# A change to a kernel

A Trainium2 kernel in raw Bass. Each change is traced through the code before it is run; then its result is given, and at the end why.

## The reference

~~~python
import numpy as np
import jax
import jax.numpy as jnp
def _softmax(x, axis=-1):
    return jax.nn.softmax(x, axis=axis)
def _gelu(x):
    return jax.nn.gelu(x, approximate=True)
def _silu(x):
    return jax.nn.silu(x)
def _sigmoid(x):
    return jax.nn.sigmoid(x)
def _layernorm(x, axis=-1, eps=1e-05):
    m = jnp.mean(x, axis=axis, keepdims=True)
    v = jnp.var(x, axis=axis, keepdims=True)
    return (x - m) / jnp.sqrt(v + eps)
def _scatter_add(tgt, idx, src, axis=0):
    return tgt.at[idx].add(src)
def _segment_sum(src, seg, n):
    return jax.ops.segment_sum(src, seg, n)
kernel_name = 'mk_rec_standalone_d1_rec_r8_242de6'
def setup_inputs(seed: int=0):
    np.random.seed(seed)
    _w = jnp.asarray
    def _rec_inputs():
        import jax
        import jax.numpy as jnp
        _rk = jax.random.key(seed)
        r_x = -0.000718957 + 1.00057 * jax.random.normal(jax.random.fold_in(_rk, 1), (512, 40, 32), jnp.float32)
        return r_x
    r_x = _rec_inputs()
    def _L0_rec_setup():
        import jax, jax.numpy as jnp
        import numpy as np
        B, F0, D = (256, 40, 32)
        LAYER0, LAYER1 = (128, 128)
        key = jax.random.key(seed)
        k1, k2, k3 = jax.random.split(key, 3)
        x = jax.random.normal(k1, (B, F0, D), dtype=jnp.float32)
        W0 = jax.random.normal(k2, (F0, F0, LAYER0), dtype=jnp.float32) * 0.05
        b0 = jnp.zeros((LAYER0,), dtype=jnp.float32)
        W1 = jax.random.normal(k3, (F0, LAYER0 // 2, LAYER1), dtype=jnp.float32) * 0.05
        b1 = jnp.zeros((LAYER1,), dtype=jnp.float32)
        return {'x': x, 'W0': W0, 'b0': b0, 'W1': W1, 'b1': b1}
    _L0_rec_all = _L0_rec_setup()
    _L0_rec_in = {k: v for k, v in _L0_rec_all.items() if k in ('W0', 'b0', 'W1', 'b1')}
    del _L0_rec_all
    return {'r_x': r_x, 'L0_rec_W0': _L0_rec_in['W0'], 'L0_rec_b0': _L0_rec_in['b0'], 'L0_rec_W1': _L0_rec_in['W1'], 'L0_rec_b1': _L0_rec_in['b1']}
def reference(r_x, L0_rec_W0, L0_rec_b0, L0_rec_W1, L0_rec_b1):
    import jax
    import jax.numpy as jnp
    def _L0_rec_ref(x, W0, b0, W1, b1):
        import jax, jax.numpy as jnp
        import numpy as np
        B, F0, D = (256, 40, 32)
        LAYER0, LAYER1 = (128, 128)
        h0 = jax.nn.relu(jnp.einsum('bid,bjd,ijs->bsd', x, x, W0) + b0[None, :, None])
        half = LAYER0 // 2
        next_hidden, direct0 = (h0[:, :half, :], h0[:, half:, :])
        direct1 = jax.nn.relu(jnp.einsum('bid,bjd,ijs->bsd', x, next_hidden, W1) + b1[None, :, None])
        result = jnp.concatenate([direct0, direct1], axis=1)
        return jnp.sum(result, axis=-1)
    y = _L0_rec_ref(r_x, L0_rec_W0, L0_rec_b0, L0_rec_W1, L0_rec_b1)
    return y
_drawn_inputs = setup_inputs
def setup_inputs(seed=0):
    import zlib
    import numpy as np
    out = dict(_drawn_inputs(seed))
    spreads = {'L0_rec_b0': (0.0, 0.312), 'L0_rec_b1': (0.0, 0.1)}
    factors = {}
    for name, (base, spread) in spreads.items():
        noise = np.random.default_rng([zlib.crc32(name.encode()), seed]).standard_normal(out[name].shape)
        drawn = base * np.exp(spread * noise) if base else spread * noise
        out[name] = jnp.asarray(drawn.astype(out[name].dtype))
    for name, factor in factors.items():
        out[name] = (out[name] * factor).astype(out[name].dtype)
    return out
~~~

## The kernel

This version passes the check below.

~~~python
from contextlib import ExitStack
import numpy as np
import concourse.bass as bass
from concourse import mybir
B, F, D = 512, 40, 32
S0, S1 = 128, 128
HALF = S0 // 2
N = B * D
NC = 512
CHUNKS = N // NC
BC = NC // D
XR = 2 * F
ROT = 128 // F
K0 = ROT * F
T0 = (F // 2 + 1) // ROT
K1 = 128
T1 = F * HALF // K1
T = T0 + T1
POOL, DVE, NATIVE = "pool", "dve", "native"
LAG = 5
RING = 3
BC_SLOTS, PROD_SLOTS, HI_SLOTS, LO_SLOTS = 3, 6, 14, 7
def _0(i, mode=DVE):
    return (0, tuple(t for t in (2 * i, 2 * i + 1) if t < T0), mode, 2 if i < 2 else 1)
def _1(i, mode=POOL):
    return (1, (2 * i, 2 * i + 1), mode, 0)
FULL = [_0(2), _1(0), _1(1), _0(3), _1(2, DVE), _1(3), _1(4), _1(5), _0(0), _1(6), _1(7), _0(1), _1(8), _1(9)]
PLACES = len(FULL)
START = [_0(i, NATIVE)[:3] + (1,) for i in range(4)] + [_0(0), _0(1)]
PHASES = {
    "first": [None] * (PLACES - len(START)) + START,
    "full": FULL,
    "late": [p if p[3] < 2 else None for p in FULL],
    "last": [p if p[3] < 1 else None for p in FULL],
}
PHASE_OF = {-1: "first", CHUNKS - 2: "late", CHUNKS - 1: "last"}
WAYS = (POOL, DVE, NATIVE)
def phase_of(c):
    return PHASE_OF.get(c, "full") if isinstance(c, int) else "full"
def counted(phase, k, ways):
    return sum(p is not None and p[2] in ways for p in PHASES[phase][:k])
def done(c, k=PLACES, ways=WAYS):
    if isinstance(c, int):
        return sum(counted(phase_of(b), PLACES, ways) for b in range(-1, c)) + counted(phase_of(c), k, ways)
    before = counted("first", PLACES, ways) + counted("full", k, ways)
    return counted("full", PLACES, ways) * c + before
def slot(u, k, slots):
    return ((1 + u) % RING * PLACES + k) % slots
def last_user(c, k, slots, ways):
    while True:
        k -= slots
        if k < 0:
            c, k = c - 1, k + PLACES
        if isinstance(c, int) and c < -1:
            return None
        pair = PHASES[phase_of(c)][k]
        if pair is not None and pair[2] in ways:
            return c, k, pair[2]
def rows_of(layer):
    return K1 if layer else K0
def sel_tables():
    sel = np.zeros((XR, T, 128), np.float32)
    for half in range(2):
        for t in range(T0):
            for p in range(K0):
                sel[2 * ((p // ROT + ROT * t + p % ROT) % F) + half, t, p] = 1
        for t in range(T1):
            for p in range(K1):
                sel[2 * (2 * t + p // HALF) + half, T0 + t, p] = 1
    p = np.arange(128)
    flags = np.stack([p % 2 == 1, p % ROT > 0, p % ROT < ROT - 1], 1).astype(np.float32)
    return sel, flags
def build(nc, xT, w0_ij, w0_ji, w1, sel_dram, columns_dram, yT):
    f32, f32r = mybir.dt.float32, mybir.dt.float32r
    ALU, ACT = mybir.AluOpType, mybir.ActivationFunctionType
    AX = mybir.AxisListType.X
    with ExitStack() as ctx:
        def sb(name, shape, dt=f32):
            return ctx.enter_context(nc.sbuf_tensor(name, shape, dt))
        def ps(name, shape):
            return ctx.enter_context(nc.psum_tensor(name, shape, f32))
        def sem(name):
            return ctx.enter_context(nc.semaphore(name))
        w = sb("w", [128, T, S0])
        w_hi = sb("w_hi", [128, T, S0], f32r)
        w_lo = sb("w_lo", [128, T, S0], f32r)
        sel = sb("sel", [XR, T, 128], f32r)
        columns = sb("columns", [128, 6])
        is_low, rotated, short = (columns[:, i:i + 1] for i in range(3))
        bias0, bias0h, bias1 = (columns[:, i:i + 1] for i in range(3, 6))
        x_rows = sb("x_rows", [XR, RING, NC])
        x_cut = sb("x_cut", [XR, NC], f32r)
        x_half = sb("x_half", [XR, RING, NC], f32r)
        x_left = sb("x_left", [128, RING, NC])
        outputs = sb("outputs", [128, 3, RING, NC])
        h = outputs[:, 0]
        direct0 = outputs[:, 1]
        direct1 = outputs[:, 2]
        prod = sb("prod", [128, PROD_SLOTS, 2, NC])
        prod_hi = sb("prod_hi", [128, HI_SLOTS, 2, NC], f32r)
        prod_lo = sb("prod_lo", [128, LO_SLOTS, 2, NC], f32r)
        y0 = sb("y0", [128, B])
        y1 = sb("y1", [128, B])
        flat = outputs[:].rearrange("p o i n -> p (o i n)")
        sel_in = flat[:XR, :T * 128].rearrange("p (t s) -> p t s", s=128)
        w0_back = flat[:, T * 128:(T + T0) * 128].rearrange("p (t s) -> p t s", s=S0)
        bc = ps("bc", [128, BC_SLOTS, 2, NC])
        acc0 = ps("acc0", [128, NC])
        acc1 = ps("acc1", [128, NC])
        columns_loaded, sel0_loaded, sel1_loaded = sem("columns_loaded"), sem("sel0_loaded"), sem("sel1_loaded")
        w0_loaded, w1_loaded = sem("w0_loaded"), sem("w1_loaded")
        x_rows_loaded = [sem(f"x_rows_loaded{i}") for i in range(RING)]
        x_left_loaded = [sem(f"x_left_loaded{i}") for i in range(RING)]
        sel_ready = sem("sel_ready")
        w0_summed = sem("w0_summed")
        w_hi_ready = sem("w_hi_ready")
        w_lo_ready = sem("w_lo_ready")
        x_cut_ready = sem("x_cut_ready")
        x_half_ready = sem("x_half_ready")
        bc_ready = sem("bc_ready")
        prod_ready = sem("prod_ready")
        hi_ready = sem("hi_ready")
        pool_lo_ready = sem("pool_lo_ready")
        dve_lo_ready = sem("dve_lo_ready")
        pair_done = sem("pair_done")
        h_ready = sem("h_ready")
        direct0_ready = sem("direct0_ready")
        direct1_ready = sem("direct1_ready")
        y_ready = sem("y_ready")
        y_stored = sem("y_stored")
        block = ctx.enter_context(nc.Block())
        def turns(engine, turn):
            turn(-1, -2, 0)
            turn(0, -1, 0)
            loops = (CHUNKS - 3) // RING
            with engine.Fori(0, loops) as it:
                for u in range(RING):
                    turn(it * RING + (1 + u), u, it)
            for c in range(1 + RING * loops, CHUNKS):
                turn(c, (c - 1) % RING, (c - 1) // RING)
        def ring(u, ahead=0):
            return (1 + u + ahead) % RING
        def filling(u, it, ahead):
            return it + ((1 + u + ahead) // RING + 1)
        def has_layer0(c):
            return not isinstance(c, int) or -1 <= c < CHUNKS - 1
        def layer0_end(c):
            return 1 + max(k for k, p in enumerate(PHASES[phase_of(c)])
                           if p is not None and p[0] == 0 and p[3] == 1)
        def at(c, place):
            return PLACES - 1 if isinstance(c, int) and c == -1 else place
        def has_before(c):
            return not isinstance(c, int) or c >= 1
        def makes_x(c):
            return not isinstance(c, int) or -1 <= c < CHUNKS - 3
        def wait_halves_free(engine, c, k, slots):
            user = last_user(c, k, slots, (POOL, DVE))
            if user is not None:
                engine.wait_ge(pair_done, done(user[0], user[1] + 1))
        @block.sync
        def _(sp):
            def load_chunk(c, i):
                x_of = xT[:, bass.ds(c * NC, NC)].unsqueeze(1)
                sp.dma_start(x_rows[:, i, :], x_of.broadcast_to([F, 2, NC])).then_inc(x_rows_loaded[i], 16)
                sp.dma_start(x_left[:K0, i, :], x_of.broadcast_to([F, ROT, NC])).then_inc(x_left_loaded[i], 16)
            sp.dma_start(columns[:], columns_dram).then_inc(columns_loaded, 16)
            load_chunk(0, 0)
            sp.dma_start(sel_in[:, :T0, :], sel_dram[:, :T0, :]).then_inc(sel0_loaded, 16)
            load_chunk(1, 1)
            sp.dma_start(sel_in[:, T0:, :], sel_dram[:, T0:, :]).then_inc(sel1_loaded, 16)
            load_chunk(2, 2)
            def refill(c, i):
                sp.wait_ge(x_half_ready, c - (RING - 1))
                sp.wait_ge(prod_ready, done(c - (RING + 1)))
                load_chunk(c, i)
            loops = (CHUNKS - RING - 1) // RING
            refill(RING, 0)
            with sp.Fori(0, loops) as it:
                for u in range(RING):
                    refill(it * RING + (RING + 1 + u), (1 + u) % RING)
            for c in range(RING + 1 + RING * loops, CHUNKS):
                refill(c, c % RING)
            sp.wait_ge(y_ready, 1)
            sp.dma_start(yT[:HALF, :], y0[HALF:, :]).then_inc(y_stored, 16)
            sp.dma_start(yT[HALF:, :], y1[:]).then_inc(y_stored, 16)
            sp.wait_ge(y_stored, 32)
        @block.gpsimd
        def _(pool):
            def halve(c, i):
                pool.wait_ge(x_cut_ready, c + 1)
                nc.gpsimd.tensor_tensor(x_half[:, i, :], x_rows[:, i, :], x_cut[:].bitcast(f32),
                                        ALU.subtract).then_inc(x_half_ready, 1)
            halve(0, 0)
            pool.wait_ge(w_hi_ready, 1)
            nc.gpsimd.tensor_tensor(w_lo[:K0, :T0, :], w[:K0, :T0, :], w_hi[:K0, :T0, :].bitcast(f32),
                                    ALU.subtract).then_inc(w_lo_ready, 1)
            halve(1, 1)
            pool.wait_ge(w_hi_ready, 2)
            nc.gpsimd.tensor_tensor(w_lo[:, T0:, :], w[:, T0:, :], w_hi[:, T0:, :].bitcast(f32),
                                    ALU.subtract).then_inc(w_lo_ready, 1)
            def turn(c, u, it):
                for k, pair in enumerate(PHASES[phase_of(c)]):
                    if pair is not None and pair[2] == POOL:
                        p, hi, lo = slot(u, k, PROD_SLOTS), slot(u, k, HI_SLOTS), slot(u, k, LO_SLOTS)
                        pool.wait_ge(hi_ready, done(c, k + 1, (POOL, DVE)))
                        wait_halves_free(pool, c, k, LO_SLOTS)
                        nc.gpsimd.tensor_tensor(prod_lo[:, lo], prod[:, p], prod_hi[:, hi].bitcast(f32),
                                                ALU.subtract).then_inc(pool_lo_ready, 1)
                    if k == X_AT and makes_x(c):
                        if has_before(c) or c == 0:
                            pool.wait_ge(bc_ready, done(c))
                        halve(c + 3, ring(u, 3))
            turns(pool, turn)
        @block.scalar
        def _(act):
            act.dma_start(w[:K0, :T0, :], w0_ij).then_inc(w0_loaded, 16)
            act.dma_start(w0_back[:K0], w0_ji).then_inc(w0_loaded, 16)
            act.dma_start(w[:, T0:, :], w1).then_inc(w1_loaded, 16)
            def cut(c, i, times):
                act.wait_ge(x_rows_loaded[i], times * 16)
                if not isinstance(c, int) or c > 0:
                    act.wait_ge(x_half_ready, c)
                nc.scalar.activation(x_cut[:], x_rows[:, i, :], ACT.Copy, scale=is_low[:XR]).then_inc(x_cut_ready, 1)
            act.wait_ge(columns_loaded, 16)
            cut(0, 0, 1)
            act.wait_ge(sel0_loaded, 16)
            nc.scalar.copy(sel[:, :T0, :], sel_in[:, :T0, :]).then_inc(sel_ready, 1)
            act.wait_ge(w0_summed, 1)
            nc.scalar.copy(w_hi[:K0, :T0, :], w[:K0, :T0, :]).then_inc(w_hi_ready, 1)
            cut(1, 1, 1)
            act.wait_ge(sel1_loaded, 16)
            nc.scalar.copy(sel[:, T0:, :], sel_in[:, T0:, :]).then_inc(sel_ready, 1)
            act.wait_ge(w1_loaded, 16)
            nc.scalar.copy(w_hi[:, T0:, :], w[:, T0:, :]).then_inc(w_hi_ready, 1)
            def read_acc0(c, i, pairs):
                act.wait_ge(pair_done, pairs)
                nc.scalar.activation(h[:HALF, i, :], acc0[:HALF, :], ACT.Relu, bias=bias0h[:HALF])
                nc.scalar.activation(h[HALF:, i, :], acc0[:HALF, :], ACT.Relu, bias=bias0h[HALF:]).then_inc(h_ready, 1)
                nc.scalar.activation(direct0[HALF:, i, :], acc0[HALF:, :], ACT.Relu, bias=bias0[HALF:]).then_inc(direct0_ready, 1)
            def read_acc1(c, i):
                act.wait_ge(pair_done, done(c))
                nc.scalar.activation(direct1[:, i, :], acc1[:], ACT.Relu, bias=bias1).then_inc(direct1_ready, 1)
            def turn(c, u, it):
                for k, pair in enumerate(PHASES[phase_of(c)]):
                    if pair is not None and pair[2] != NATIVE:
                        layer, tiles, mode, ahead = pair
                        rows, nt, hi = rows_of(layer), len(tiles), slot(u, k, HI_SLOTS)
                        act.wait_ge(prod_ready, done(c, k + 1))
                        wait_halves_free(act, c, k, HI_SLOTS)
                        of = bc[:rows, slot(u, k, BC_SLOTS), :nt, :] if mode == DVE else prod[:rows, slot(u, k, PROD_SLOTS), :nt, :]
                        nc.scalar.copy(prod_hi[:rows, hi, :nt, :], of).then_inc(hi_ready, 1)
                    if k == ACC1_AT and has_before(c):
                        read_acc1(c - 1, ring(u, -1))
                    if k == at(c, ACC0_AT) and has_layer0(c):
                        read_acc0(c + 1, ring(u, 1), done(c, layer0_end(c)))
                    if k == X_AT and makes_x(c):
                        cut(c + 3, ring(u, 3), filling(u, it, 3))
                if isinstance(c, int) and c == CHUNKS - 1:
                    read_acc1(c, ring(u))
            turns(act, turn)
        @block.vector
        def _(dve):
            dve.wait_ge(w0_loaded, 32)
            dve.wait_ge(columns_loaded, 16)
            for t, flag in ((0, rotated), (T0 - 1, short)):
                nc.vector.scalar_tensor_tensor(w[:K0, t, :], w0_back[:K0, t, :], flag[:K0],
                                               w[:K0, t, :], ALU.mult, ALU.add)
            nc.vector.tensor_tensor(w[:K0, 1:T0 - 1, :], w[:K0, 1:T0 - 1, :], w0_back[:K0, 1:T0 - 1, :],
                                    ALU.add).then_inc(w0_summed, 1)
            dve.wait_ge(w0_summed, 1)
            def reduce0(c, i):
                dve.wait_ge(direct0_ready, c + 1)
                nc.vector.tensor_reduce(y0[HALF:, bass.ds(c * BC, BC)],
                                        direct0[HALF:, i, :].rearrange("p (b d) -> p b d", d=D), AX, ALU.add)
            def reduce1(c, i):
                dve.wait_ge(direct1_ready, c + 1)
                return nc.vector.tensor_reduce(y1[:, bass.ds(c * BC, BC)],
                                               direct1[:, i, :].rearrange("p (b d) -> p b d", d=D), AX, ALU.add)
            def low(c, u, k, layer, tiles):
                rows, nt, hi, lo = rows_of(layer), len(tiles), slot(u, k, HI_SLOTS), slot(u, k, LO_SLOTS)
                dve.wait_ge(hi_ready, done(c, k + 1, (POOL, DVE)))
                wait_halves_free(dve, c, k, LO_SLOTS)
                nc.vector.tensor_tensor(prod_lo[:rows, lo, :nt, :], bc[:rows, slot(u, k, BC_SLOTS), :nt, :],
                                        prod_hi[:rows, hi, :nt, :].bitcast(f32), ALU.subtract).then_inc(dve_lo_ready, 1)
            def turn(c, u, it):
                places = PHASES[phase_of(c)]
                owed = None
                for k, pair in enumerate(places):
                    if pair is not None:
                        layer, tiles, mode, ahead = pair
                        rows, nt, i = rows_of(layer), len(tiles), ring(u, ahead)
                        b, p = slot(u, k, BC_SLOTS), slot(u, k, PROD_SLOTS)
                        dve.wait_ge(bc_ready, done(c, k + 1))
                        if layer == 0 and tiles[0] == 0:
                            dve.wait_ge(x_left_loaded[i], filling(u, it, ahead) * 16)
                        if layer == 1 and tiles[0] == 0:
                            dve.wait_ge(h_ready, c + 1)
                        if mode != DVE:
                            user = last_user(c, k, PROD_SLOTS, (POOL, NATIVE))
                            if user is not None and user[2] == POOL:
                                dve.wait_ge(pool_lo_ready, done(user[0], user[1] + 1, (POOL,)))
                            elif user is not None:
                                dve.wait_ge(pair_done, done(user[0], user[1] + 1))
                        fixed = (h if layer else x_left)[:rows, i, :].unsqueeze(1).broadcast_to([rows, nt, NC])
                        to = bc[:rows, b, :nt, :] if mode == DVE else prod[:rows, p, :nt, :]
                        nc.vector.tensor_tensor(to, bc[:rows, b, :nt, :], fixed, ALU.mult).then_inc(prod_ready, 1)
                    if owed is not None:
                        low(c, u, owed, *places[owed][:2])
                    owed = k if pair is not None and pair[2] == DVE else None
                    if owed is not None and (k + 1 == PLACES or places[k + 1] is None):
                        low(c, u, owed, *places[owed][:2])
                        owed = None
                    if k == at(c, REDUCE0_AT) and has_layer0(c):
                        reduce0(c + 1, ring(u, 1))
                    if k == REDUCE1_AT and has_before(c):
                        reduce1(c - 1, ring(u, -1))
                if isinstance(c, int) and c == CHUNKS - 1:
                    reduce1(c, ring(u)).then_inc(y_ready, 1)
            turns(dve, turn)
        @block.tensor
        def _(pe):
            def broadcast(c, u, k):
                pair = PHASES[phase_of(c)][k]
                if pair is None:
                    return
                layer, tiles, mode, ahead = pair
                i, b = ring(u, ahead), slot(u, k, BC_SLOTS)
                if layer == 0 and tiles[0] == 0:
                    pe.wait_ge(x_half_ready, c + ahead + 1)
                if isinstance(c, int) and c == 0 and layer == 1 and tiles[0] == 0:
                    pe.wait_ge(sel_ready, 2)
                user = last_user(c, k, BC_SLOTS, WAYS)
                if user is not None and user[2] == DVE:
                    pe.wait_ge(dve_lo_ready, done(user[0], user[1] + 1, (DVE,)))
                elif user is not None:
                    pe.wait_ge(prod_ready, done(user[0], user[1] + 1))
                for e, t in enumerate(tiles):
                    last = nc.tensor.matmul(bc[:rows_of(layer), b, e, :], sel[:, layer * T0 + t, :rows_of(layer)],
                                            x_half[:, i, :], start=True, stop=True)
                last.then_inc(bc_ready, 1)
            def contract(c, u, k):
                pair = PHASES[phase_of(c)][k]
                if pair is None:
                    return
                layer, tiles, mode, ahead = pair
                rows, acc = rows_of(layer), acc1 if layer else acc0
                p, hi, lo = slot(u, k, PROD_SLOTS), slot(u, k, HI_SLOTS), slot(u, k, LO_SLOTS)
                first, final = tiles[0] == 0, tiles[-1] == (T1 if layer else T0) - 1
                if first and layer == 0:
                    if isinstance(c, int) and c + ahead == 0:
                        pe.wait_ge(w0_summed, 1)
                    else:
                        pe.wait_ge(direct0_ready, c + ahead)
                    if isinstance(c, int) and c + ahead == 1:
                        pe.wait_ge(w_lo_ready, 1)
                if first and layer == 1:
                    if isinstance(c, int) and c == 0:
                        pe.wait_ge(w_lo_ready, 2)
                    else:
                        pe.wait_ge(direct1_ready, c)
                if mode == NATIVE:
                    pe.wait_ge(prod_ready, done(c, k + 1))
                    for e, t in enumerate(tiles):
                        last = nc.tensor.matmul(acc[:], w[:rows, layer * T0 + t, :], prod[:rows, p, e, :],
                                                start=(first and e == 0), stop=(final and e == len(tiles) - 1))
                else:
                    pe.wait_ge(hi_ready, done(c, k + 1, (POOL, DVE)))
                    for e, t in enumerate(tiles):
                        nc.tensor.matmul(acc[:], w_hi[:rows, layer * T0 + t, :], prod_hi[:rows, hi, e, :],
                                         start=(first and e == 0), stop=False)
                        nc.tensor.matmul(acc[:], w_lo[:rows, layer * T0 + t, :], prod_hi[:rows, hi, e, :],
                                         start=False, stop=False)
                    lo_ready = pool_lo_ready if mode == POOL else dve_lo_ready
                    pe.wait_ge(lo_ready, done(c, k + 1, (mode,)))
                    for e, t in enumerate(tiles):
                        last = nc.tensor.matmul(acc[:], w_hi[:rows, layer * T0 + t, :], prod_lo[:rows, lo, e, :],
                                                start=False, stop=(final and e == len(tiles) - 1))
                last.then_inc(pair_done, 1)
            pe.wait_ge(sel_ready, 1)
            def turn(c, u, it):
                start = PLACES - len(START) if isinstance(c, int) and c == -1 else 0
                for k in range(start, start + LAG if start else 0):
                    broadcast(c, u, k)
                for k in range(start, PLACES):
                    if k + LAG < PLACES:
                        broadcast(c, u, k + LAG)
                    elif not isinstance(c, int) or c < CHUNKS - 1:
                        broadcast(c + 1, u + 1, k + LAG - PLACES)
                    contract(c, u, k)
            turns(pe, turn)
ACC1_AT = 3
ACC0_AT = 8
REDUCE1_AT = 6
REDUCE0_AT = 10
X_AT = 11
def kernel(r_x, L0_rec_W0, L0_rec_b0, L0_rec_W1, L0_rec_b1):
    import concourse.bacc as bacc
    from concourse.bass_utils import run_bass_kernel_spmd
    f32 = mybir.dt.float32
    x, w0, w1 = np.asarray(r_x), np.asarray(L0_rec_W0), np.asarray(L0_rec_W1)
    p, q = np.ogrid[:K0, :T0]
    i = p // ROT + 0 * q
    j = (i + ROT * q + p % ROT) % F
    sel, flags = sel_tables()
    b0, b1 = np.asarray(L0_rec_b0), np.asarray(L0_rec_b1)
    arrays = {
        "x_dram": np.ascontiguousarray(x.transpose(1, 0, 2).reshape(F, N)),
        "w0_ij_dram": np.ascontiguousarray(w0[i, j]),
        "w0_ji_dram": np.ascontiguousarray(w0[j, i]),
        "w1_dram": np.ascontiguousarray(w1.reshape(T1, K1, S1).transpose(1, 0, 2)),
        "sel_dram": sel,
        "columns_dram": np.concatenate([flags, np.stack([b0, np.tile(b0[:HALF], 2), b1], 1)], 1),
    }
    nc = bacc.Bacc("TRN2", target_bir_lowering=False, num_devices=1)
    d = {k: nc.dram_tensor(k, v.shape, f32, kind="ExternalInput").ap() for k, v in arrays.items()}
    y = nc.dram_tensor("y_dram", (S0 - HALF + S1, B), f32, kind="ExternalOutput").ap()
    build(nc, d["x_dram"], d["w0_ij_dram"], d["w0_ji_dram"], d["w1_dram"], d["sel_dram"],
          d["columns_dram"], y)
    r = run_bass_kernel_spmd(nc, [arrays], core_ids=[0])
    return np.ascontiguousarray(r.results[0]["y_dram"].T)
~~~

## The check

Each version is built for the chip and then run in the instruction-level simulator with its race detector on. The run must end, and the outputs must be finite and agree with the reference within bounds. A version can fail by a data race, a semaphore race, a deadlock, NaN or inf, wrong values, a read of memory that it has not written, or a refusal by the build. The simulator fills memory that was never written with NaN and refuses most reads of bytes that still belong to an earlier tile.

## Change 1, to the kernel above

~~~diff
--- before.py
+++ after.py
@@ -335,8 +335,9 @@
                 elif user is not None:
                     pe.wait_ge(prod_ready, done(user[0], user[1] + 1))
                 for e, t in enumerate(tiles):
-                    last = nc.tensor.matmul(bc[:rows_of(layer), b, e, :], sel[:, layer * T0 + t, :rows_of(layer)],
-                                            x_half[:, i, :], start=True, stop=True)
+                    g = slice(32 * e, 32 * e + 32) if layer else slice(0, XR)
+                    last = nc.tensor.matmul(bc[:rows_of(layer), b, e, :], sel[g, layer * T0 + t, :rows_of(layer)],
+                                            x_half[g, i, :], start=True, stop=True)
                 last.then_inc(bc_ready, 1)
             def contract(c, u, k):
                 pair = PHASES[phase_of(c)][k]
~~~

### Trace

1. The diff has one hunk, in `broadcast` on TensorE. For layer 1 the contraction partitions of `sel` and `x_half` shrink from all 80 (`XR = 2 * F`) to `slice(32 * e, 32 * e + 32)`. Layer 0 gets `slice(0, XR)`, which is the full range. The output `bc[:rows_of(layer), b, e, :]`, the waits and `last.then_inc(bc_ready, 1)` are untouched. No buffer, semaphore or slot count changes.

2. Constants: F = 40, HALF = 64, ROT = 3, K0 = 120, T0 = 21 // 3 = 7, K1 = 128, T1 = 40*64/128 = 20, XR = 80. Layer 1 pairs are `(2 * i, 2 * i + 1)` for i = 0..9, so e = 0 takes t = 2i and e = 1 takes t = 2i+1.

3. Operand legality. With e = 0 both operands start at partition 0, and with e = 1 both start at partition 32. The two slices have 32 rows each and lie inside the 80 rows allocated. The Trainium skill's TensorE page lists row tiles at 0/32/64/96, with the row taken from where the operands start in SBUF, so a 32-row tile at 32 is a proper position. The output starts at partition 0 with 128 columns and 512 fp32, one bank. Nothing printed gives a reason for refusal.

4. Do two row tiles now write one bank? `bc` is [128, 3, 2, 512] fp32, so each (b, e) is its own 2 KiB bank. The e = 0 matmul goes to bank 2b and the e = 1 matmul to bank 2b+1, which differ. With `acc0` and `acc1` that fills the eight banks. A later use of the same slot is held by `pe.wait_ge(dve_lo_ready, ...)` or `pe.wait_ge(prod_ready, ...)`, and those waits are unchanged. No collision is found.

5. Does the increment on the last matmul still cover the first, now that they sit in different row groups? The TensorE page states that MATMULs start and complete in program order even across row tiles, and that one increment on the last tile is sound. VectorE waits on `bc_ready`, so its read of both banks is ordered.

6. Is everything read already written? `x_half[g, i, :]` lies inside the 80 rows written by `halve`. The wait `pe.wait_ge(x_half_ready, c + ahead + 1)` is made at the layer 0 broadcast with tiles[0] == 0 for that chunk. `sel[g, T0 + t, :]` comes from the second ScalarE copy, guarded at c = 0 by `pe.wait_ge(sel_ready, 2)`. No unwritten bytes are read.

7. Does the 32-row window hold the ones of the selection table? `sel_tables` sets `sel[2 * (2 * t + p // HALF) + half, T0 + t, p] = 1`. For tile t the ones are at rows 4t and 4t+1 (p < 64), and 4t+2 and 4t+3 (p >= 64). The broadcast must therefore contract rows 4t..4t+3.

8. First trip, i = 0: t = 0, e = 0 needs rows 0..3, and the window 0..31 holds them. Then t = 1, e = 1 needs rows 4..7, but the window is 32..63. Every entry of `sel[32:64, T0 + 1, :]` is 0 because the table starts from `np.zeros`. The matmul has `start=True`, so it writes 0 over the whole bank `bc[:, b, 1, :]`.

9. Middle trips. At i = 3, t = 6 needs 24..27 (inside 0..31) and t = 7 needs 28..31 (outside 32..63). At i = 4, t = 8 needs 32..35 (outside 0..31) and t = 9 needs 36..39 (inside 32..63). At i = 7, t = 14 needs 56..59 (outside) and t = 15 needs 60..63 (inside).

10. Last trips: i = 8 and 9 need rows 64..79, and neither window reaches them. The surviving tiles are t = 0, 2, 4, 6, 9, 11, 13, 15, which is 8 of 20. The other 12 broadcast zeros in every chunk.

11. Could a rearranged table or weight layout compensate? `kernel` still passes `sel` from the unchanged `sel_tables`, `w1_dram` is still `w1.reshape(T1, K1, S1)`, and `x_rows` is still loaded as x row f at partitions 2f and 2f+1. Nothing moves the ones.

12. Consequence: the product `bc * h` is 0 for those 12 tiles, so `acc1` lacks 24 of the 40 values of index i in the layer 1 einsum. All values stay finite: zeros subtract to zero, and Relu plus bias of a partial sum is finite. `y1` then misses more than half of its terms, far beyond rounding, while `y0` stays right because layer 0 keeps all 80 rows.

13. Weighing: no wait or increment count changed, so no hang or semaphore race arises from the hunk. A row-tile ordering complaint or a build refusal is only a remote possibility. The zeroed broadcasts are certain on every schedule. The forecast is a completed run whose `direct1` half disagrees with the reference.

Verdict before the run: it gives wrong values (chance of passing: 2 in 100).

### Result

The version gave wrong values.

~~~text
output 0 (512, 192): relative error 3.878e-01 (under 2e-2 is asked for); farthest at (89, 83): 28.722204208374023 for 104.61846923828125
~~~

## Trying a fix

Steps 7 to 10: windows chosen by `e` miss the ones of 12 tiles. The message's point (89, 83) lies in the `y1` columns, 28.72 for 104.62. The window must follow `t`, and `_1` must pair tiles from different windows to keep two row groups.

~~~diff
--- before.py
+++ after.py
@@ -24,5 +24,5 @@
     return (0, tuple(t for t in (2 * i, 2 * i + 1) if t < T0), mode, 2 if i < 2 else 1)
 def _1(i, mode=POOL):
-    return (1, (2 * i, 2 * i + 1), mode, 0)
+    return (1, (i, i + T1 // 2), mode, 0)
 FULL = [_0(2), _1(0), _1(1), _0(3), _1(2, DVE), _1(3), _1(4), _1(5), _0(0), _1(6), _1(7), _0(1), _1(8), _1(9)]
 PLACES = len(FULL)
@@ -336,5 +336,5 @@
                     pe.wait_ge(prod_ready, done(user[0], user[1] + 1))
                 for e, t in enumerate(tiles):
-                    g = slice(32 * e, 32 * e + 32) if layer else slice(0, XR)
+                    g = slice(t // 8 * 32, min(t // 8 * 32 + 32, XR)) if layer else slice(0, XR)
                     last = nc.tensor.matmul(bc[:rows_of(layer), b, e, :], sel[g, layer * T0 + t, :rows_of(layer)],
                                             x_half[g, i, :], start=True, stop=True)
~~~

Rows 4t..4t+3 always lie in window t // 8, and pairs (i, i + 10) always join two windows. Tile 0 stays first and tile 19 last, so `start`, `stop` and the waits hold; weights and selection follow `t`. The new risk is the 16-row window at partition 64, a legal row tile start. Sums in `acc1` only change order, so a pass is expected. Chance of passing: 93 in 100.

The patched version passed the check.

The pass confirms that the values agree and that the build takes the 16-row window at partition 64; the patched version was not run on a chip. The patch cures the fault and adds no wait. It gives up windows fixed by `e`. The `_1` hunk serves the two row groups rather than the values, and no run tested either hunk alone; nor does a pass show that matmuls overlap.

## Why change 1 failed

The deciding rule comes from the code: a tile's contraction window must contain every nonzero row of that tile's block of the selection table. Before the change `sel[:, ...]` with `x_half[:, i, :]` contracted all 80 rows, so any placement of the ones was covered. A chip would compute the same zeros, since the window and the table fix them whatever the timing (not run on a chip).

The trace in hindsight. The forecast was right. Steps 7 to 10 decided it, by setting rows 4t to 4t+3 of the table against the two windows, and their counts hold on a recount.

The result settles that the build accepts the row slices and that the run ends with wrong values and no reported race, which answers the doubts left in step 13. The farthest element lies in the `direct1` half that step 13 named. The patched version passes with a pair's matmuls still in different row groups, which agrees with steps 4 and 5 on separate banks and ordered completion, though a simulator run does not prove them for a chip.

To carry over. When a matmul against a selection table is cut to fewer contraction rows, work out for every tile which rows hold the ones and confirm that the tile's window contains them.
